# A change to a kernel

A Trainium2 kernel in Tile. Each change is traced through the code before it is run; then its result is given, and at the end why.

## The inputs

From the reference program:

~~~python
kernel_name = 'mk_recurrent_d4_jaxref_r8_c793d5'
~~~

The reference program's inputs, by name, type and shape:

~~~text
L0_attn_x: float32 [8, 512, 128]
L0_attn_Wq: float32 [128, 128]
L0_attn_bq: float32 [128]
L0_attn_Wk: float32 [128, 128]
L0_attn_bk: float32 [128]
L0_attn_Wv: float32 [128, 128]
L0_attn_bv: float32 [128]
L0_attn_Wo: float32 [128, 128]
L0_attn_bo: float32 [128]
L0_ffn_qweights: int32 [6, 128, 128]
L0_ffn_scales: float32 [6, 128, 8]
L0_ffn_biases: float32 [6, 128]
L0_ffn_lora_a: float32 [6, 32, 128]
L0_ffn_lora_b: float32 [6, 128, 32]
L0_ffn_ln_gamma: float32 [3, 128]
L0_ffn_ln_beta: float32 [3, 128]
L1_attn_Wk: float32 [128, 128]
L1_attn_Wv: float32 [128, 128]
L1_attn_Wr: float32 [128, 128]
L1_attn_Wo: float32 [128, 128]
L1_attn_time_decay: float32 [128]
L1_attn_time_first: float32 [128]
L1_attn_time_mix_key: float32 [128]
L1_attn_time_mix_value: float32 [128]
L1_attn_time_mix_receptance: float32 [128]
L1_ffn_router_w: float32 [8, 128]
L1_ffn_expert_bias: float32 [8]
L1_ffn_w1: float32 [8, 256, 128]
L1_ffn_w3: float32 [8, 256, 128]
L1_ffn_w2: float32 [8, 128, 256]
L1_ffn_sw1: float32 [2, 256, 128]
L1_ffn_sw3: float32 [2, 256, 128]
L1_ffn_sw2: float32 [2, 128, 256]
L2_attn_wq: float32 [128, 128]
L2_attn_wk: float32 [128, 128]
L2_attn_wv: float32 [128, 128]
L2_attn_wgq: float32 [128, 64]
L2_attn_wgk: float32 [128, 64]
L2_attn_wgv: float32 [128, 64]
L2_attn_r_out_w: float32 [64, 128]
L2_attn_gate_local_w: float32 [16, 8]
L2_attn_gate_remote_w: float32 [16, 8]
L2_attn_w_out: float32 [128, 128]
L2_ffn_theta: float32 [128, 128]
L2_ffn_phi: float32 [128, 128]
L2_ffn_theta_noise: float32 [128, 128]
L2_ffn_phi_noise: float32 [128, 128]
L3_attn_Wq: float32 [128, 2048]
L3_attn_Wk: float32 [128, 2048]
L3_attn_Wv: float32 [128, 2048]
L3_attn_Wo: float32 [2048, 128]
L3_attn_omega: float32 [16, 32]
L3_attn_mu_raw: float32 [16]
L3_attn_sigma_raw: float32 [16]
L3_attn_eta_raw: float32 [16]
L3_attn_gamma_raw: float32 [16]
L3_attn_tau: float32 [16]
L3_attn_nu_raw: float32 [16]
L3_ffn_ln_gamma: float32 [128]
L3_ffn_ln_beta: float32 [128]
L3_ffn_mu: float32 [128, 16, 16]
L3_ffn_scale: float32 [1]
L3_ffn_w1: float32 [16, 128, 32]
L3_ffn_b1: float32 [16, 32]
L3_ffn_w2: float32 [16, 32, 128]
L3_ffn_b2: float32 [16, 128]
~~~

## The kernel

This version passes the check below. Parts that the changes do not touch are left out, as marked.

~~~python
import math
from contextlib import ExitStack
import concourse.bass as bass
import concourse.tile as tile
from concourse import mybir
from concourse.bass import ts
from concourse.masks import make_identity
F32 = mybir.dt.float32
I32 = mybir.dt.int32
AF = mybir.ActivationFunctionType
ALU = mybir.AluOpType
AX = mybir.AxisListType
PSUM = bass.MemoryType.PSUM
P = 128
B = 8
S = 512
NT = B * S
TB = 512
NTB = NT // TB
NTILE = NT // P
NEG = -1.0e30
EPS = 1e-5
class Net:
    def __init__(self, ctx, tc, ins):
        self.tc = tc
        self.nc = nc = tc.nc
        self.ins = ins
        cp = ctx.enter_context(tc.tile_pool(name="consts", bufs=1))
        self.cp = cp
        self.ident = cp.tile([P, P], F32, tag="ident", name="ident")
        make_identity(nc, self.ident)
        self.ones = cp.tile([P, P], F32, tag="ones", name="ones")
        nc.gpsimd.memset(self.ones, 1.0)
        self.inv_d = cp.tile([P, 1], F32, tag="inv_d", name="inv_d")
        nc.gpsimd.memset(self.inv_d, 1.0 / P)
        self.neg_half = cp.tile([P, 1], F32, tag="neg_half", name="neg_half")
        nc.gpsimd.memset(self.neg_half, -0.5)
        self.cmat = cp.tile([P, P], F32, tag="cmat", name="cmat")
        nc.vector.tensor_scalar(self.cmat, self.ident, -1.0 / P, None, ALU.add)
        self.hm = cp.tile([P, 16], F32, tag="hm", name="hm")
        nc.gpsimd.memset(self.hm, 1.0)
        nc.gpsimd.affine_select(
            out=self.hm, in_=self.hm, compare_op=ALU.is_ge, fill=0.0,
            base=0, pattern=[[-8, 16]], channel_multiplier=1,
        )
# ... lines 46 to 51 stand in the diff
        t = pool.tile(list(src.shape), src.dtype, tag=name, name=name)
        (engine or self.nc.sync).dma_start(t, src)
        return t
    def in_order(self, engine):
        tc = self.tc
        class Ordered:
            def __getattr__(self, name):
                op = getattr(engine, name)
                def call(*args, **kwargs):
                    ins = op(*args, **kwargs)
                    tc.keep_in_program_order(ins)
                    return ins
                return call
        return Ordered()
    def token_sums(self, stat, t, sq, col):
        for k in range(TB // P):
            self.nc.tensor.matmul(
                stat[:, 4 * t + k : 4 * t + k + 1], lhsT=sq[:, ts(k, P)], rhs=col,
                start=True, stop=True,
            )
    def over_rows(self, ps, r, t):
        for k in range(TB // P):
            self.nc.tensor.matmul(
                ps[:, ts(k, P)],
                lhsT=r[:, 4 * t + k : 4 * t + k + 1].to_broadcast([P, P]),
                rhs=self.ident, start=True, stop=True,
            )
    def inv_std(self, pool, stat):
        n = stat.shape[1]
        var = pool.tile([P, n], F32, tag="var", name="var")
        self.nc.vector.tensor_scalar(var, stat, EPS, None, ALU.add)
        r = pool.tile([P, n], F32, tag="rstd", name="rstd")
        self.nc.gpsimd.tensor_tensor(r, var, self.neg_half.to_broadcast([P, n]), ALU.pow)
        return r
    def layer_norm(self, x, xn, gamma=None, beta=None):
        nc, tc = self.nc, self.tc
        with tc.tile_pool(name="ln_s", bufs=3) as sp, tc.tile_pool(
            name="ln_p", bufs=5, space=PSUM
        ) as pp, tc.tile_pool(name="ln_st", bufs=1, space=PSUM) as stp:
            stat = stp.tile([P, NTILE], F32, tag="stat", name="stat")
            def sums(g):
                st = stat[:, 8 * g : 8 * g + 8]
                for t in range(2):
                    cols = ts(2 * g + t, TB)
                    ps = pp.tile([P, TB], F32, tag="ps", name="ps")
                    nc.tensor.matmul(ps, lhsT=self.cmat, rhs=x[:, cols], start=True, stop=True)
                    nc.vector.tensor_copy(xn[:, cols], ps)
                    sq = sp.tile([P, TB], F32, tag="sq", name="sq")
                    nc.scalar.activation(sq, ps, AF.Square)
                    self.token_sums(st, t, sq, self.inv_d)
                return self.inv_std(sp, st)
            def scaled(g, r):
                for t in range(2):
                    cols = ts(2 * g + t, TB)
                    ps = pp.tile([P, TB], F32, tag="ps", name="ps")
                    self.over_rows(ps, r, t)
                    nc.vector.tensor_tensor(xn[:, cols], xn[:, cols], ps, ALU.mult)
                    if gamma is not None:
                        nc.vector.tensor_scalar(
                            xn[:, cols], xn[:, cols], gamma, beta, ALU.mult, ALU.add
                        )
            last = None
            for g in range(NTB // 2):
                r = sums(g)
                if last is not None:
                    scaled(*last)
                last = (g, r)
            scaled(*last)
    def gated_add(self, x, s, g, t, pool):
        nc = self.nc
        sg = pool.tile([P, TB], F32, tag="sg", name="sg")
        nc.scalar.activation(sg, g, AF.Silu)
        pr = pool.tile([P, TB], F32, tag="pr", name="pr")
        nc.vector.tensor_tensor(pr, s[:, ts(t, TB)], sg, ALU.mult)
        nc.gpsimd.tensor_tensor(x[:, ts(t, TB)], x[:, ts(t, TB)], pr, ALU.add)
    def softmax_exp(self, pool, ps, scale, mask, H, K):
        nc = self.nc
        s = pool.tile([P, H, K], F32, tag="sm_s", name="sm_s")
        nc.vector.scalar_tensor_tensor(
            s, ps, scale, mask.unsqueeze(1).to_broadcast([P, H, K]), ALU.mult, ALU.add
        )
        mx = pool.tile([P, H], F32, tag="sm_m", name="sm_m")
        nc.vector.tensor_reduce(mx, s, AX.X, ALU.max)
        nc.gpsimd.tensor_tensor(
            s, s, mx.unsqueeze(2).to_broadcast([P, H, K]), ALU.subtract
        )
        e = pool.tile([P, H, K], F32, tag="sm_e", name="sm_e")
        nc.scalar.activation(e, s, AF.Exp)
        return e
    def window_mask(self, m, W, first):
        nc = self.nc
        nc.gpsimd.memset(m, 0.0)
        for i in range(P // W):
            q = m[i * W : (i + 1) * W, :]
            if first and i == 0:
                nc.gpsimd.affine_select(
                    out=q, in_=q, compare_op=ALU.is_ge, fill=NEG,
                    base=0, pattern=[[-1, 2 * W]], channel_multiplier=1,
                )
                continue
            nc.gpsimd.affine_select(
                out=q, in_=q, compare_op=ALU.is_ge, fill=NEG,
                base=W, pattern=[[-1, 2 * W]], channel_multiplier=1,
            )
            nc.gpsimd.affine_select(
                out=q, in_=q, compare_op=ALU.is_ge, fill=NEG,
                base=-1, pattern=[[1, 2 * W]], channel_multiplier=-1,
            )
def l0_attention(net, xn, s_out):
    nc, tc = net.nc, net.tc
    W, H, HD = 64, 16, 8
    AHEAD = 3
    scale = HD**-0.5
    with ExitStack() as st:
        p1 = st.enter_context(tc.tile_pool(name="a0_1", bufs=1))
        p2 = st.enter_context(tc.tile_pool(name="a0_2", bufs=2))
        p3 = st.enter_context(tc.tile_pool(name="a0_3", bufs=3))
        p5 = st.enter_context(tc.tile_pool(name="a0_5", bufs=AHEAD + 1))
        p_sc = st.enter_context(tc.tile_pool(name="a0_sc", bufs=2, space=PSUM))
        p_t = st.enter_context(tc.tile_pool(name="a0_t", bufs=3, space=PSUM))
        p_av = st.enter_context(tc.tile_pool(name="a0_av", bufs=1, space=PSUM))
        w = net.load(p1, "a0_w")
        bias = net.load(p1, "a0_b")
        masks = []
        for first in (True, False):
# ... lines 177 to 182 stand in the diff
            nc.gpsimd.memset(vw, 1.0)
            vws.append(vw)
        sums = p_av.tile([P, 2, H, HD + 1], F32, tag="av", name="av")
        pe, dve, act, pool = (
            net.in_order(e) for e in (nc.tensor, nc.vector, nc.scalar, nc.gpsimd)
        )
        q, kb, ot = {}, {}, {}
        def project(b):
# ... lines 191 to 210 stand in the diff
            vw = vws[b % 2]
            for w0, n in ((0, 4), (4, 3)):
                ps = p_t.tile([P, 4, P], F32, tag="t", name="ps_v")
                for i in range(n):
                    c0 = b * S + (w0 + i) * W
                    pe.matmul(
# ... lines 217 to 246 stand in the diff
                ALU.mult, ALU.add,
            )
            mx = p5.tile([P, 8], F32, tag="mx", name="mx")
            dve.tensor_reduce(mx, e[u], AX.X, ALU.max)
            pool.tensor_tensor(
                e[u], e[u], mx.unsqueeze(2).to_broadcast([P, 8, 2 * W]), ALU.subtract
            )
        def turned(u):
            pts = []
            for g in range(2):
                tp = p_t.tile([P, 4, P], F32, tag="t", name="tp")
                for j in range(4):
                    pe.transpose(tp[:, j, :], e[u][:, 4 * g + j, :], net.ident)
                pt = p3.tile([P, 4, P], F32, tag="pt", name="pt")
                act.copy(pt, tp)
                pts.append(pt)
            return pts
        def weigh(u, pts):
            b, m, hh = u // U, u // 2 % 4, u % 2
            for g in range(2):
                for j in range(4):
                    h = 8 * hh + 4 * g + j
                    for i in range(2):
                        pe.matmul(
                            sums[i * W : (i + 1) * W, m % 2, h, :],
                            lhsT=pts[g][:, j, ts(i, W)],
                            rhs=vws[b % 2][:, max(2 * m + i - 1, 0), h, :],
                            start=True, stop=True,
                        )
        def norm(u):
            av = sums[:, u // 2 % 2]
            rec = p3.tile([P, H], F32, tag="rec", name="rec")
            dve.reciprocal(rec, av[:, :, HD])
            o = p3.tile([P, H, HD], F32, tag="o", name="o")
            dve.tensor_tensor(
                o, av[:, :, 0:HD], rec.unsqueeze(2).to_broadcast([P, H, HD]), ALU.mult
            )
            return o
        def out_rows(u, o):
            b, m = u // U, u // 2 % 4
            tp = p_t.tile([P, 4, P], F32, tag="t", name="tpo")
            pe.transpose(tp[:, 0, :], o.rearrange("p h d -> p (h d)"), net.ident)
            if m == 0:
                ot[b] = p2.tile([P, S], F32, tag="ot", name="ot")
            act.activation(ot[b][:, ts(m, P)], tp[:, 0, :], AF.Identity, bias=bias[:, 2:3])
        def finish(b):
            ps = p_t.tile([P, S], F32, tag="t", name="ps_o")
            pe.matmul(ps, lhsT=w[:, 3, :], rhs=ot[b], start=True, stop=True)
            dve.tensor_scalar(s_out[:, ts(b, S)], ps, bias[:, 3:4], None, ALU.add)
        N = B * U
        for _ in project(0):
            pass
        for u in range(AHEAD):
            scores(u)
        act.activation(e[0], e[0], AF.Exp)
        act.activation(e[1], e[1], AF.Exp)
        todo = iter(())
        for u in range(N + 2):
            if u < N and u % U == 0 and u // U + 1 < B:
                todo = project(u // U + 1)
            ended = u >= 1 and u <= N and u % 2 == 0
            if u < N:
                pts = turned(u)
            if ended:
                o = norm(u - 1)
# ... lines 312 to 322 left out
def l0_ffn(net, x, xn, s):
    nc, tc = net.nc, net.tc
    with ExitStack() as st:
        p1 = st.enter_context(tc.tile_pool(name="f0_1", bufs=1))
# ... lines 327 to 333 left out
        bias = net.load(p1, "f0_b")
        gb = net.load(p1, "f0_g")
        sc = p1.tile([P, 6, P], F32, tag="sc", name="sc")
        for g in range(8):
            nc.sync.dma_start(
                sc[16 * g : 16 * g + 16, :, :].rearrange("p a b -> p (a b)"),
# ... lines 340 to 344 left out
        nc.vector.tensor_tensor(wt, wt, sc, ALU.mult)
        for i in range(6):
            ps = pp.tile([P, TB], F32, tag="ps", name="ps_l")
# ... lines 348 to 351 left out
        for blk in range(3):
            w0 = wt[:, 2 * blk, :]
            mean = p3.tile([P, 1], F32, tag="mean", name="mean")
            nc.vector.tensor_reduce(mean, w0, AX.X, ALU.add)
            nc.vector.tensor_scalar(mean, mean, 1.0 / P, None, ALU.mult)
            nc.vector.tensor_scalar(w0, w0, mean, None, ALU.subtract)
        ps = pp.tile([P, TB], F32, tag="ps", name="ps_b")
        nc.tensor.matmul(ps[:, 0:6], lhsT=net.cmat, rhs=bias, start=True, stop=True)
# ... lines 360 to 363 left out
        def feed(g):
            cols = slice(2 * g * TB, 2 * g * TB + 2 * TB)
            h = hs[:, cols]
            for blk in range(3):
# ... lines 368 to 371 left out
                for t in range(2):
                    ps = pp.tile([P, TB], F32, tag="ps", name="ps_0")
# ... lines 374 to 380 left out
                    nc.scalar.activation(sq, ps, AF.Square, bias=bc[:, i0 : i0 + 1])
                    net.token_sums(stat, t, sq, net.inv_d)
                r = net.inv_std(p3, stat)
                yield
                for t in range(2):
                    ps = pp.tile([P, TB], F32, tag="ps", name="ps_r")
                    net.over_rows(ps, r, t)
                    nc.vector.tensor_tensor(c[:, ts(t, TB)], c[:, ts(t, TB)], ps, ALU.mult)
                nc.scalar.activation(
                    c, c, AF.Gelu, bias=gb[:, 3 + blk : 4 + blk], scale=gb[:, blk : blk + 1]
                )
                yield
                for t in range(2):
                    ps = pp.tile([P, TB], F32, tag="ps", name="ps_1")
# ... lines 395 to 397 left out
                    nc.vector.scalar_tensor_tensor(
                        h[:, ts(t, TB)], ps, bias[:, i1 : i1 + 1], src[:, ts(t, TB)],
                        ALU.add, ALU.add,
                    )
                yield
        live = []
        for g in range(NTB // 2):
            live.append(feed(g))
# ... lines 406 to 410 left out
def l1_layer(net, x, xn, s_out):
    nc, tc = net.nc, net.tc
    with ExitStack() as st:
        experts = L1Experts(net, st)
        p1 = st.enter_context(tc.tile_pool(name="a1_1", bufs=1))
        p2 = st.enter_context(tc.tile_pool(name="a1_2", bufs=2))
# ... lines 417 to 436 left out
            ps = pp.tile([P, S], F32, tag="ps", name="ps_mix")
# ... lines 438 to 449 left out
        for i in range(2):
            row = []
            for nm, v in (("mx", -1e38), ("num", 0.0), ("den", 0.0)):
                a = p1.tile([P, S + 1], F32, tag=f"{nm}{i}", name=f"{nm}{i}")
                nc.gpsimd.memset(a[:, 0:1], v)
                row.append(a)
            states.append(row)
        def work(tag):
            return p2.tile([P, S], F32, tag=tag, name=tag)
        def attend(b):
            mx, num, den = states[b % 2]
            k, v = work("k"), work("v")
            nc.scalar.copy(k, mixed(0, b))
            nc.scalar.copy(v, mixed(1, b))
            nc.vector.tensor_tensor_scan(
                mx[:, 1 : S + 1], td.to_broadcast([P, S]), k, -1e38, ALU.add, ALU.max
# ... lines 466 to 468 left out
            ex = p2.tile([P, 4, S], F32, tag="ex", name="ex")
# ... lines 470 to 489 left out
            ps = pp.tile([P, S], F32, tag="ps", name="ps_o")
            nc.tensor.matmul(ps, lhsT=w[:, 3, :], rhs=up, start=True, stop=True)
            nc.scalar.copy(s_out[:, ts(b, S)], ps)
# ... lines 493 to 495 left out
class L1Experts:
    E, NE, NH = 8, 10, 2
    def __init__(self, net, st):
        nc, tc = net.nc, net.tc
        self.net = net
        self.p1 = p1 = st.enter_context(tc.tile_pool(name="f1_1", bufs=1))
        self.p2 = st.enter_context(tc.tile_pool(name="f1_2", bufs=2))
# ... lines 503 to 517 left out
    def route(self, xn):
        net, nc, tc, p1, E = self.net, self.net.nc, self.net.tc, self.p1, self.E
# ... lines 520 to 524 left out
        def per_e(a):
            return a.unsqueeze(2).to_broadcast(shp)
        lg = big("lg")
        with tc.tile_pool(name="f1_lg", bufs=1, space=PSUM) as plg:
# ... lines 529 to 533 left out
            nc.vector.tensor_tensor(lg, ps, self.eb.unsqueeze(1).to_broadcast(shp), ALU.add)
        def first_max(a, n):
            m, oh, fr = small(f"m{n}"), big(f"oh{n}"), small(f"fr{n}")
            nc.vector.tensor_reduce(m, a, AX.X, ALU.max)
            nc.vector.tensor_tensor(oh, a, per_e(m), ALU.is_equal)
            nc.vector.tensor_tensor(oh, oh, self.rev.unsqueeze(1).to_broadcast(shp), ALU.mult)
            nc.vector.tensor_reduce(fr, oh, AX.X, ALU.max)
# ... lines 541 to 543 left out
        lg2 = big("lg2")
        nc.vector.scalar_tensor_tensor(lg2, oh1, NEG, lg, ALU.mult, ALU.add)
        m2, oh2 = first_max(lg2, 2)
        g1, g2 = small("g1"), small("g2")
        nc.vector.tensor_tensor(g2, m2, m1, ALU.subtract)
        nc.scalar.activation(g2, g2, AF.Exp)
        nc.vector.tensor_scalar(g1, g2, 1.0, None, ALU.add)
        nc.vector.reciprocal(g1, g1)
        nc.vector.tensor_tensor(g2, g2, g1, ALU.mult)
        nc.vector.tensor_tensor(oh1, oh1, per_e(g1), ALU.mult)
        nc.vector.tensor_tensor(oh2, oh2, per_e(g2), ALU.mult)
        cw = big("cw")
        nc.vector.tensor_tensor(cw, oh1, oh2, ALU.add)
        with tc.tile_pool(name="f1_c", bufs=2, space=PSUM) as p_c:
            for t in range(NTB):
                pc = p_c.tile([P, TB], F32, tag="c", name="ps_cwt")
                for k in range(4):
                    nc.tensor.transpose(pc[0:E, ts(k, P)], cw[:, 4 * t + k, :], net.ident)
                cwt = self.p2.tile([E, TB], F32, tag="cwt", name="cwt")
                nc.vector.tensor_copy(cwt, pc[0:E, :])
                nc.sync.dma_start(self.cwd[t], cwt)
    def open_psum(self, st):
        tc = self.net.tc
        self.p_a = st.enter_context(tc.tile_pool(name="f1_a", bufs=2, space=PSUM))
        self.p_b = st.enter_context(tc.tile_pool(name="f1_b", bufs=2, space=PSUM))
        self.p_y = st.enter_context(tc.tile_pool(name="f1_y", bufs=2, space=PSUM))
    def block(self, x, xn, s, t):
        net, nc, E, NE, NH = self.net, self.net.nc, self.E, self.NE, self.NH
        p3 = self.p3
        cbs = []
        for e in range(E):
            cb = self.pcb.tile([P, TB], F32, tag="cb", name="cb")
            nc.sync.dma_start(cb, self.cwd[t][e].partition_broadcast(P))
            cbs.append(cb)
        xt = xn[:, ts(t, TB)]
        acc = self.p_y.tile([P, TB], F32, tag="y", name="acc")
        for e in range(NE):
            xs = xt
            if e < E:
                xs = cbs[e]
                nc.vector.tensor_tensor(xs, xt, xs, ALU.mult)
            for j in range(NH):
                pa = self.p_a.tile([P, TB], F32, tag="a", name="pa")
                nc.tensor.matmul(
                    pa, lhsT=self.w1[:, e, ts(j, P)], rhs=xt, start=True, stop=True
                )
                pb = self.p_b.tile([P, TB], F32, tag="b", name="pb")
                nc.tensor.matmul(
                    pb, lhsT=self.w3[:, e, ts(j, P)], rhs=xs, start=True, stop=True
                )
                a = p3.tile([P, TB], F32, tag="a", name="a")
                nc.scalar.activation(a, pa, AF.Silu)
                h = p3.tile([P, TB], F32, tag="h", name="h")
                nc.vector.tensor_tensor(h, a, pb, ALU.mult)
                nc.tensor.matmul(
                    acc, lhsT=self.w2[:, e, j, :], rhs=h,
                    start=(e == 0 and j == 0), stop=(e == NE - 1 and j == NH - 1),
                )
        net.gated_add(x, s, acc, t, self.p2)
def l2_attention(net, xn, s_out):
    nc, tc = net.nc, net.tc
    W, H, HD = 32, 16, 8
    LH, LD, NL, CH = 8, 64, 64, 8
    AHEAD = 3
    scale = 1.0 / math.sqrt(HD)
# ... lines 609 to 615 stand in the diff
        p_t = st.enter_context(tc.tile_pool(name="a2_t", bufs=3, space=PSUM))
        p_av = st.enter_context(tc.tile_pool(name="a2_av", bufs=1, space=PSUM))
        w = net.load(p1, "a2_w")
        wg = net.load(p1, "a2_g")
        wr = net.load(p1, "a2_r")
        gate = net.load(p1, "a2_gate")
        wo = net.load(p1, "a2_o")
        gm = p1.tile([P, 2, H, HD], F32, tag="gm", name="gm")
        for i in range(2):
            nc.vector.tensor_scalar(
                gm[:, i, :, :], net.hm.unsqueeze(2).to_broadcast([P, H, HD]),
                gate[:, i : i + 1], None, ALU.mult,
            )
        masks = []
        for first in (True, False):
            m = p1.tile([P, 2 * W], F32, tag=f"mask{first}", name=f"mask{first}")
            net.window_mask(m, W, first)
            masks.append(m)
        lmask = p1.tile([P, S // P, NL], F32, tag="lmask", name="lmask")
        nc.gpsimd.memset(lmask, 0.0)
        nc.gpsimd.affine_select(
            out=lmask, in_=lmask, compare_op=ALU.is_ge, fill=NEG,
            base=0, pattern=[[P, S // P], [-CH, NL]], channel_multiplier=1,
        )
        half = p1.tile([P, 2], F32, tag="half", name="half")
        nc.gpsimd.memset(half, 0.0)
        nc.gpsimd.memset(half[0:64, 0:1], 1.0)
        nc.gpsimd.memset(half[64:128, 1:2], 1.0)
        vws, gvs = [], []
        for i in range(2):
            vw = p1.tile([P, 15 * H // 2, 2, HD + 1], F32, tag=f"vw{i}", name=f"vw{i}")
            nc.vector.tensor_copy(
                vw, half.unsqueeze(1).unsqueeze(3).to_broadcast([P, 15 * H // 2, 2, HD + 1])
            )
            vws.append(vw)
            gv = p1.tile([P, LH // 2, 2, HD + 1], F32, tag=f"gv{i}", name=f"gv{i}")
            nc.vector.tensor_copy(
                gv, half.unsqueeze(1).unsqueeze(3).to_broadcast([P, LH // 2, 2, HD + 1])
            )
            gvs.append(gv)
        sums = p_av.tile([P, 2, H + LH, HD + 1], F32, tag="av", name="av")
        pe, dve, act, pool = (
            net.in_order(e) for e in (nc.tensor, nc.vector, nc.scalar, nc.gpsimd)
        )
        q, kb, gq, gkb, gates, lt, rt, rr = ({} for _ in range(8))
        def psum(name):
            return p_t.tile([P, S], F32, tag="t", name=name)
        def sb(tag, rows=P, pool=p2):
            return pool.tile([rows, S], F32, tag=tag, name=tag)
        def by_halves(out, ps, n):
            dve.tensor_tensor(
                out,
                ps.rearrange("p (n i d) -> p n i d", i=2, d=HD),
                half.unsqueeze(1).unsqueeze(3).to_broadcast([P, n, 2, HD]),
                ALU.mult,
            )
        def project(b):
# ... lines 673 to 692 stand in the diff
            act.copy(q[b], ps)
            yield
            xp = p2.tile([P, NL], F32, tag="xp", name="xp")
            dve.tensor_reduce(xp, xb.rearrange("p (n c) -> p n c", c=CH), AX.X, ALU.add)
            dve.tensor_scalar(xp, xp, 1.0 / CH, None, ALU.mult)
            ps = psum("ps_gq")
# ... lines 699 to 706 stand in the diff
            for half_at in (0, 64):
                pe.matmul(
                    ps[half_at : half_at + NL, NL : NL + LD], lhsT=xp, rhs=wg[:, 2, :],
                    start=True, stop=True,
                )
            gkb[b] = p2.tile([LD, LH, NL], F32, tag="gkb", name="gkb")
            dve.tensor_tensor(
                gkb[b],
                ps[0:LD, 0:NL].unsqueeze(1).to_broadcast([LD, LH, NL]),
                net.hm[0:LD, 0:LH].unsqueeze(2).to_broadcast([LD, LH, NL]),
                ALU.mult,
            )
            by_halves(gvs[b % 2][:, :, :, 0:HD], ps[:, NL : NL + LD], LH // 2)
            yield
            for w0 in range(0, 15, 4):
                n = min(4, 15 - w0)
                ps = psum("ps_v")
                for i in range(n):
                    c0 = b * S + (w0 + i) * W
                    for half_at in (0, 64):
                        pe.matmul(
                            ps[half_at : half_at + 2 * W, ts(i, P)],
                            lhsT=xn[:, c0 : c0 + 2 * W], rhs=w[:, 2, :],
                            start=True, stop=True,
                        )
                by_halves(
                    vws[b % 2][:, 8 * w0 : 8 * (w0 + n), :, 0:HD], ps[:, 0 : n * P], 8 * n
                )
                yield
            gates[b] = []
            for i in range(2):
                ps = psum("ps_g")
                pe.matmul(
                    ps, lhsT=gm[:, i, :, :].rearrange("p h d -> p (h d)"), rhs=q[b],
                    start=True, stop=True,
                )
                g = sb(f"gate{i}")
                act.activation(g, ps, AF.Sigmoid)
                gates[b].append(g)
                yield
        U = 6
        e = {}
        def scores(u):
            b, m0, hh = u // U, u // 3 % 2 * 2, u % 3
            sc = p_sc.tile([P, 2, 8, 2 * W], F32, tag="sc", name="sc")
            for d in range(2):
                m = m0 + d
                if hh == 2:
                    pe.matmul(
# ... lines 756 to 767 stand in the diff
                mask = lmask[:, m0 + d, :] if hh == 2 else masks[min(m0 + d, 1)]
                dve.scalar_tensor_tensor(
                    e[u][:, d], sc[:, d], scale,
                    mask.unsqueeze(1).to_broadcast([P, 8, 2 * W]), ALU.mult, ALU.add,
                )
            a = e[u].rearrange("p m h k -> p (m h) k")
            mx = p5.tile([P, 16], F32, tag="mx", name="mx")
            dve.tensor_reduce(mx, a, AX.X, ALU.max)
            pool.tensor_tensor(
                a, a, mx.unsqueeze(2).to_broadcast([P, 16, 2 * W]), ALU.subtract
            )
        def turned(u):
            pts = []
            for d in range(2):
                tp = p_t.tile([P, 4, P], F32, tag="t", name="tp")
                for j in range(4):
                    pe.transpose(
                        tp[:, j, :],
                        e[u][:, d, 2 * j : 2 * j + 2, :].rearrange("p h k -> p (h k)"),
                        net.ident,
                    )
                pt = p3.tile([P, 4, P], F32, tag="pt", name="pt")
                act.copy(pt, tp)
                pts.append(pt)
            return pts
        def weigh(u, pts):
            b, m0, hh = u // U, u // 3 % 2 * 2, u % 3
            for d in range(2):
                for j in range(4):
                    h = 8 * hh + 2 * j
                    if hh == 2:
                        pe.matmul(
                            sums[:, d, h : h + 2, :], lhsT=pts[d][:, j, :],
                            rhs=gvs[b % 2][:, j, :, :], start=True, stop=True,
                        )
                        continue
                    for i in range(4):
                        w0 = max(4 * (m0 + d) + i - 1, 0)
                        pe.matmul(
                            sums[i * W : (i + 1) * W, d, h : h + 2, :],
                            lhsT=pts[d][:, j, ts(i, W)],
                            rhs=vws[b % 2][:, 8 * w0 + 4 * hh + j, :, :],
                            start=True, stop=True,
                        )
        def norm():
            rec = p3.tile([P, 2, H + LH], F32, tag="rec", name="rec")
            dve.reciprocal(rec, sums[:, :, :, HD])
            o = p3.tile([P, 2, (H + LH) * HD], F32, tag="o", name="o")
            for d in range(2):
                dve.tensor_tensor(
                    o[:, d].rearrange("p (h d) -> p h d", d=HD), sums[:, d, :, 0:HD],
                    rec[:, d].unsqueeze(2).to_broadcast([P, H + LH, HD]), ALU.mult,
                )
            return o
        def out_rows(u, o):
            b, m0 = u // U, u // 3 % 2 * 2
            if m0 == 0:
                lt[b], rt[b] = sb("lt"), sb("rt", LD)
            tp = p_t.tile([P, 2, 2, P], F32, tag="t", name="tpo")
            for d in range(2):
                pe.transpose(tp[:, 0, d, :], o[:, d, 0:P], net.ident)
                pe.transpose(tp[0:LD, 1, d, :], o[:, d, P : P + LD], net.ident)
            cols = slice(m0 * P, m0 * P + 2 * P)
            dve.tensor_tensor(
                lt[b][:, cols], gates[b][0][:, cols],
                tp[:, 0].rearrange("p d q -> p (d q)"), ALU.mult,
            )
            act.copy(rt[b][:, cols], tp[0:LD, 1].rearrange("p d q -> p (d q)"))
        def finish(b):
            ps = psum("ps_r")
            pe.matmul(ps, lhsT=wr, rhs=rt[b], start=True, stop=True)
            rr[b] = sb("rr")
            dve.tensor_tensor(rr[b], gates[b][1], ps, ALU.mult)
            pool.tensor_tensor(rr[b], rr[b], lt[b], ALU.add)
            yield
            ps = psum("ps_o")
            pe.matmul(ps, lhsT=wo, rhs=rr[b], start=True, stop=True)
            act.copy(s_out[:, ts(b, S)], ps)
            yield
# ... lines 847 to 887 left out
def cosine(nc, out, ang, half_pi):
    nc.vector.scalar_tensor_tensor(out, ang, -1.0, ang, ALU.mult, ALU.max)
    nc.scalar.activation(out, out, AF.Sin, bias=half_pi, scale=-1.0)
def l2_ffn(net, x, xn, s):
    nc, tc = net.nc, net.tc
    with ExitStack() as st:
        p1 = st.enter_context(tc.tile_pool(name="f2_1", bufs=1))
# ... lines 895 to 906 left out
        for t in range(NTB):
            sqs = []
            for i in range(2):
                ps = pp.tile([P, TB], F32, tag="ps", name="ps")
# ... lines 911 to 915 left out
                sqs.append(sq)
# ... lines 917 to 921 left out
def l3_attention(net, xn, s_out):
    nc, tc = net.nc, net.tc
    H, DH = 16, 64
    NQ = S // P
    PK = P * NQ * (NQ + 1) // 2
# ... lines 927 to 929 left out
    with ExitStack() as st:
        p1 = st.enter_context(tc.tile_pool(name="a3_1", bufs=1))
        pw = st.enter_context(tc.tile_pool(name="a3_w", bufs=2))
        p2 = st.enter_context(tc.tile_pool(name="a3_2", bufs=2))
        p3 = st.enter_context(tc.tile_pool(name="a3_3", bufs=3))
        par = p1.tile([P, 6, H], F32, tag="par", name="par")
# ... lines 936 to 938 left out
        sp = p1.tile([P, 4, H], F32, tag="sp", name="sp")
# ... lines 940 to 942 left out
        nc.scalar.activation(sp, sp, AF.Ln, bias=net.ones[:, 0:1])
        nc.vector.scalar_tensor_tensor(sp, raw, 0.0, sp, ALU.max, ALU.add)
        sig2, eta2, gam2, nu = (sp[:, i, :] for i in range(4))
        def vec(tag):
            return p1.tile([P, H], F32, tag=tag, name=tag)
        mu, nmu, v_e2, v_0, coef = vec("mu"), vec("nmu"), vec("v_e2"), vec("v_0"), vec("coef")
        nc.scalar.activation(mu, par[:, 0, :], AF.Exp, scale=-1.0)
# ... lines 950 to 969 left out
        with tc.tile_pool(name="a3_t", bufs=1) as pt_:
# ... lines 971 to 981 left out
        nc.vector.tensor_copy(
            selc,
            net.ident.rearrange("p (a d) -> p a d", d=32).unsqueeze(2).to_broadcast([P, 4, 4, 32]),
# ... lines 985 to 991 left out
        with tc.tile_pool(name="a3_d", bufs=1) as pd:
            di = pd.tile([P, PK], I32, tag="di", name="di")
            for i in range(NQ):
                cols = slice(off[i], off[i] + w[i])
# ... lines 996 to 1002 left out
        p_s = st.enter_context(tc.tile_pool(name="a3_s", bufs=1, space=PSUM))
# ... lines 1004 to 1011 left out
        class Tables:
            def __init__(self, h):
                self.h, self.hs = h, slice(h, h + 1)
# ... lines 1015 to 1027 left out
            def products(self):
# ... lines 1029 to 1031 left out
                act.copy(self.wvo, ps[:, 0:P])
                for nm, sel, src in (("ct", selc, cos), ("sn", sels, sin)):
# ... lines 1034 to 1040 left out
                    act.copy(t, ps)
# ... lines 1042 to 1051 left out
            def bias(self):
# ... lines 1053 to 1057 left out
        class Pair:
            def __init__(self, n):
                self.h, self.b = 2 * n // B, 2 * n % B
                self.hs = slice(self.h, self.h + 1)
                self.xb = [xn[:, ts(self.b + x, S)] for x in range(2)]
                self.ps, self.r, self.sq = {}, {}, {}
                self.kn, self.qn, self.ek, self.sc = {}, {}, {}, {}
# ... lines 1065 to 1071 left out
            def rotate(self, x):
                ps = self.ps[x]
                ct, sn = (
                    t.unsqueeze(1).to_broadcast([P, 2, S])
# ... lines 1076 to 1082 left out
                r = self.r[x] = p2.tile([P, 2, S], F32, tag="r", name="r")
# ... lines 1084 to 1102 left out
            def key_lengths(self, x):
                kn = p2.tile([P, S], F32, tag="kn", name="kn")
                act.activation(kn, self.kn[x], AF.Identity, bias=k_0[:, self.hs])
                self.kn[x] = kn
            def key_terms(self, x):
                self.ek[x] = p2.tile([P, PK], F32, tag="ek", name="ek")
# ... lines 1109 to 1117 left out
            def scores(self, x):
                sc = self.sc[x] = p_s.tile([P, 3 * S], F32, tag="s", name="sc")
                for i in ORDER:
                    pe.matmul(
                        tile_of(sc, i), lhsT=self.r[x][:, 1, ts(i, P)],
                        rhs=self.r[x][:, 0, 0 : w[i]], start=True, stop=True,
                    )
            def halved(self, x):
                sc = self.sc[x][:, 0:PK]
                dve.scalar_tensor_tensor(sc, sc, -2.0, self.ek[x], ALU.mult, ALU.add)
            def scaled(self, x):
                sc = self.sc[x][:, 0:PK]
                dve.tensor_tensor(sc, sc, self.tables.E, ALU.mult)
            def distances(self, x):
                if x == 0:
                    self.y = p2.tile([P, 2, PK], F32, tag="y", name="y")
                for i in ORDER:
                    dve.scalar_tensor_tensor(
                        tile_of(self.y[:, x], i), tile_of(self.sc[x], i),
# ... lines 1137 to 1142 left out
            def logits(self):
                G = self.tables.G.unsqueeze(1).to_broadcast([P, 2, PK])
                dve.scalar_tensor_tensor(self.y, self.y, coef[:, self.hs], G, ALU.mult, ALU.add)
                self.mx = p2.tile([P, NQ, 2], F32, tag="mx", name="mx")
                self.sm = p2.tile([P, 2, NQ], F32, tag="sm", name="sm")
            def maxima(self, i):
                dve.tensor_reduce(
                    self.mx[:, i, :], tile_of(self.y, i), AX.X, ALU.max, negate=True
                )
            def exps(self, x, i):
# ... lines 1153 to 1155 left out
                act.activation(
                    yi, yi, AF.Exp, bias=self.mx[:, i, x : x + 1],
# ... lines 1158 to 1168 left out
            def keep_values(self, x):
                u = p2.tile([P, NQ, P], F32, tag="u", name="u")
                act.copy(u, self.u[x])
# ... lines 1172 to 1177 left out
            def keep(self, x, part):
                at, n, _ = banks[part]
                if x not in self.at:
                    self.at[x] = p2.tile([P, PK], F32, tag="at", name="at")
                act.copy(self.at[x][:, at : at + n], self.tp[x, part][:, 0:n])
# ... lines 1183 to 1191 left out
            def normalise(self, x):
                into = acc[:, self.b + x]
                o = self.o[x] = (
                    into if self.h == 0 else p2.tile([P, NQ, P], F32, tag="o", name="o")
                )
                if x == 0:
                    r = self.sm[:, x].unsqueeze(2).to_broadcast([P, NQ, P])
                    dve.tensor_tensor(o, self.po[x], r, ALU.mult)
                    return
                for i in ORDER:
                    act.activation(
                        o[:, i, :], self.po[x][:, i, :], AF.Copy, scale=self.sm[:, x, i : i + 1]
# ... lines 1204 to 1208 left out
            def finish(self, x):
# ... lines 1210 to 1212 left out
                act.copy(s_out[:, ts(self.b + x, S)], tp)
        N = H * B // 2
        tables, pairs = {}, {}
        def tables_step(t, part):
            h, k = 2 * t // B + 1, t % (B // 2)
            if t < 0 or h >= H:
# ... lines 1219 to 1231 left out
            elif k == 3 and part == "d":
                tables[h].bias()
        T = tables[0] = Tables(0)
        for part in (T.decay, T.exp, T.squares, T.variances, T.log, T.bias, T.products):
# ... lines 1236 to 1251 left out
        for t in range(-2, N + 3):
# ... lines 1253 to 1263 left out
            if done and done.h == H - 1:
                done.finish(0)
                done.finish(1)
def l3_ffn(net, x, xn, s, out=None):
# ... lines 1268 to 1270 left out
    with ExitStack() as st:
        p1 = st.enter_context(tc.tile_pool(name="f3_1", bufs=1))
        p2 = st.enter_context(tc.tile_pool(name="f3_2", bufs=2))
# ... lines 1274 to 1284 left out
        with tc.tile_pool(name="f3_n", bufs=1, space=PSUM) as pn:
            sq = p2.tile([P, ES], F32, tag="sqm", name="sqm")
# ... lines 1287 to 1289 left out
            nrm = p2.tile([P, ES], F32, tag="nrm", name="nrm")
# ... lines 1291 to 1294 left out
            stat = pn.tile([P, NTILE], F32, tag="st", name="ps_st")
            for t in range(NTB):
                sq = p2.tile([P, TB], F32, tag="sq", name="sq")
# ... lines 1298 to 1305 left out
        with tc.tile_pool(name="f3_l", bufs=2, space=PSUM) as p_l, tc.tile_pool(
            name="f3_t", bufs=2, space=PSUM
        ) as p_t, tc.tile_pool(name="f3_d", bufs=2, space=PSUM) as p_d:
            for b in range(B):
                zt = p2.tile([P, 4, P], F32, tag="zt", name="zt")
# ... lines 1311 to 1314 left out
                nc.scalar.copy(zt, pz)
                for k in range(4):
# ... lines 1317 to 1319 left out
                    l = p2.tile([P, ES], F32, tag="l", name="l")
# ... lines 1321 to 1323 left out
                    mx = p2.tile([P, 2], F32, tag="mx", name="mx")
                    nc.vector.tensor_reduce(mx[:, 0:1], l, AX.X, ALU.max, negate=True)
                    e = p2.tile([P, ES], F32, tag="e", name="e")
                    nc.scalar.activation(
                        e, l, AF.Exp, bias=mx[:, 0:1], accum_out=mx[:, 1:2]
# ... lines 1329 to 1334 left out
                    nc.scalar.copy(comb[:, b, :, ts(k, P)], pt[:, 0:2, :])
                dx = p2.tile([P, 2, 2], F32, tag="dx", name="dx")
                dd = p2.tile([P, 2, S], F32, tag="dd", name="dd")
                nc.vector.tensor_reduce(dx[:, 0, :], lt, AX.X, ALU.max, negate=True)
                for c in range(2):
                    nc.scalar.activation(
                        dd[:, c, :], lt[:, c, :], AF.Exp, bias=dx[:, 0, c : c + 1],
# ... lines 1342 to 1348 left out
                dn = p2.tile([P, 4, 2, P], F32, tag="dn", name="dn")
# ... lines 1350 to 1360 left out
                nc.scalar.copy(slot[:, b, :], ps)
        hid = p1.tile([P, 4, P], F32, tag="hid", name="hid")
        so = p1.tile([P, B, E, SL], F32, tag="so", name="so")
        with tc.tile_pool(name="f3_h", bufs=1, space=PSUM) as p_h, tc.tile_pool(
            name="f3_e", bufs=4, space=PSUM
        ) as p_e:
# ... lines 1367 to 1373 left out
            for g in range(4):
                nc.scalar.activation(
                    hid[:, g, :], ph[:, g, :], AF.Gelu, bias=b1[:, g : g + 1]
# ... lines 1377 to 1390 left out
        with tc.tile_pool(name="f3_o", bufs=2, space=PSUM) as p_o, tc.tile_pool(
            name="f3_ot", bufs=2, space=PSUM
        ) as p_t:
            for b in range(B):
# ... lines 1395 to 1397 left out
                sb = p2.tile([P, 2, P], F32, tag="sb", name="sb")
                nc.vector.tensor_copy(sb, pt)
                ps = p_o.tile([P, S], F32, tag="o", name="ps_o")
                for c in range(2):
                    nc.tensor.matmul(
                        ps, lhsT=sb[:, c, :], rhs=comb[:, b, c, :], start=(c == 0), stop=(c == 1)
                    )
                net.gated_add(x, s, ps, b, p2)
# ... lines 1406 to 1415 left out
        net = Net(ctx, tc, ins)
# ... lines 1417 to 1432 left out
def layouts(i):
# ... lines 1434 to 1441 left out
    a["a0_w"] = stack([l0 + "W" + n for n in "qkvo"], 1, True)
# ... lines 1443 to 1449 left out
    a["a1_w"] = stack([l1 + "W" + n for n in "kvro"])
# ... lines 1451 to 1467 left out
    for n in "qk":
        w = i[l3 + "W" + n].reshape(P, 2, 16, 64).transpose(0, 2, 1, 3)
# ... lines 1470 to 1478 left out
    a["f3_scale"] = i[f3 + "scale"]
# ... lines 1480 to 1499 left out
~~~

## The check

Each version is built for the chip and then run in the instruction-level simulator with its race detector on. The run must end, and the outputs must be finite and agree with the reference within bounds. A version can fail by a data race, a semaphore race, a deadlock, NaN or inf, wrong values, a read of memory that it has not written, or a refusal by the build. The simulator fills memory that was never written with NaN and refuses most reads of bytes that still belong to an earlier tile. Tile gives a tile its slot at its first write; tiles of one tag take their slots in the order in which the code first writes them, while other ready work may be reordered; a deadlock over slots is found when the kernel is built. The race detector takes semaphore waits and drains, with what follows from them, as order. Queue order serves between TensorE's matmuls and transposes, except in the row-tile case below; on another engine it does not order a compute instruction's write after an earlier compute instruction's read, whatever the distance. It also counts as data races, when nothing orders them, two engines on one PSUM bank and 32-partition quadrant, reads included; two matmuls from different row tiles of one tiling mode into one bank and quadrant; and two Pool instructions in which different Q7 cores both read or both write the same 16 partitions, the cores being counted from each operand's start partition. A wait on an engine's compute instruction covers its earlier compute instructions. Most reads of SBUF or PSUM bytes last written under another tensor's name are refused, padding included.

## Change 1, to the kernel above

~~~diff
--- before.py
+++ after.py
@@ -46,6 +46,10 @@
         nc.gpsimd.affine_select(
             out=self.hm, in_=self.hm, compare_op=ALU.is_ge, fill=0.0,
             base=7, pattern=[[8, 16]], channel_multiplier=-1,
+        )
+        self.hm4 = cp.tile([P, 4], F32, tag="hm4", name="hm4")
+        nc.vector.tensor_reduce(
+            self.hm4, self.hm.rearrange("p (g c) -> p c g", c=4), AX.X, ALU.add
         )
     def load(self, pool, name, engine=None):
         src = self.ins[name]
@@ -177,6 +181,8 @@
             m = p1.tile([P, 2 * W], F32, tag=f"mask{first}", name=f"mask{first}")
             net.window_mask(m, W, first)
             masks.append(m)
+        kbias = p1.tile([P, 4], F32, tag="kbias", name="kbias")
+        nc.vector.tensor_scalar(kbias, net.hm4, bias[:, 1:2], None, ALU.mult)
         vws = []
         for i in range(2):
             vw = p1.tile([P, 7, H, HD + 1], F32, tag=f"vw{i}", name=f"vw{i}")
@@ -191,20 +197,16 @@
             xb = xn[:, ts(b, S)]
             ps = p_t.tile([P, S], F32, tag="t", name="ps_k")
             pe.matmul(ps, lhsT=w[:, 1, :], rhs=xb, start=True, stop=True)
-            k = p2.tile([P, S], F32, tag="k", name="k")
-            act.activation(k, ps, AF.Identity, bias=bias[:, 1:2])
-            kb[b] = p2.tile([P, H, S], F32, tag="kb", name="kb")
+            kb[b] = p2.tile([P, 4, S], F32, tag="kb", name="kb")
+            for c in range(4):
+                hm, hb = net.hm4[:, c : c + 1], kbias[:, c : c + 1]
+                if c % 2:
+                    act.activation(kb[b][:, c, :], ps, AF.Identity, scale=hm, bias=hb)
+                else:
+                    dve.tensor_scalar(kb[b][:, c, :], ps, hm, hb, ALU.mult, ALU.add)
             yield
-            def by_head(h0):
-                for h in range(h0, h0 + 4):
-                    hm = net.hm[:, h : h + 1]
-                    if h % 2:
-                        act.activation(kb[b][:, h, :], k, AF.Copy, scale=hm)
-                    else:
-                        dve.tensor_scalar(kb[b][:, h, :], k, hm, None, ALU.mult)
             ps = p_t.tile([P, S], F32, tag="t", name="ps_q")
             pe.matmul(ps, lhsT=w[:, 0, :], rhs=xb, start=True, stop=True)
-            by_head(0)
             q[b] = p2.tile([P, S], F32, tag="q", name="q")
             act.activation(q[b], ps, AF.Identity, bias=bias[:, 0:1])
             yield
@@ -217,30 +219,26 @@
                         ps[:, i, :], lhsT=xn[:, c0 : c0 + P], rhs=w[:, 2, :],
                         start=True, stop=True,
                     )
-                by_head(4 if w0 == 0 else 8)
                 act.copy(
                     vw[:, w0 : w0 + n, :, 0:HD],
                     ps[:, 0:n, :].rearrange("p n (h d) -> p n h d", d=HD),
                 )
                 yield
-            by_head(12)
-            yield
         U = 8
         e = {}
         def scores(u):
             b, m, hh = u // U, u // 2 % 4, u % 2
             sc = p_sc.tile([P, 8, 2 * W], F32, tag="sc", name="sc")
-            for c in range(2):
-                for i in range(2):
-                    n = 2 * m + i
-                    w0 = max(n - 1, 0) * W
-                    h0 = 8 * hh + 4 * c
-                    pe.matmul(
-                        sc[i * W : (i + 1) * W, 4 * c : 4 * c + 4, :],
-                        lhsT=q[b][:, ts(n, W)],
-                        rhs=kb[b][:, h0 : h0 + 4, w0 : w0 + 2 * W],
-                        start=True, stop=True,
-                    )
+            for c, i in ((0, 0), (1, 1), (0, 1), (1, 0)):
+                n = 2 * m + i
+                w0 = max(n - 1, 0) * W
+                rows = slice(64 * hh + 32 * c, 64 * hh + 32 * c + 32)
+                pe.matmul(
+                    sc[i * W : (i + 1) * W, 4 * c : 4 * c + 4, :],
+                    lhsT=q[b][rows, ts(n, W)],
+                    rhs=kb[b][rows, :, w0 : w0 + 2 * W],
+                    start=True, stop=True,
+                )
             e[u] = p5.tile([P, 8, 2 * W], F32, tag="e", name="e")
             dve.scalar_tensor_tensor(
                 e[u], sc, scale, masks[min(m, 1)].unsqueeze(1).to_broadcast([P, 8, 2 * W]),
@@ -609,7 +607,7 @@
     with ExitStack() as st:
         p1 = st.enter_context(tc.tile_pool(name="a2_1", bufs=1))
         p2 = st.enter_context(tc.tile_pool(name="a2_2", bufs=2))
-        kbp = st.enter_context(tc.tile_pool(name="a2_kb", bufs=3))
+        kbp = st.enter_context(tc.tile_pool(name="a2_kb", bufs=2))
         p3 = st.enter_context(tc.tile_pool(name="a2_3", bufs=3))
         p5 = st.enter_context(tc.tile_pool(name="a2_5", bufs=AHEAD + 1))
         p_sc = st.enter_context(tc.tile_pool(name="a2_sc", bufs=2, space=PSUM))
@@ -673,20 +671,14 @@
             xb = xn[:, ts(b, S)]
             ps = psum("ps_k")
             pe.matmul(ps, lhsT=w[:, 1, :], rhs=xb, start=True, stop=True)
-            k = sb("k")
-            act.copy(k, ps)
-            kb[b] = []
-            def by_head(hh):
-                kh = kbp.tile([P, 8, S], F32, tag="kb", name="kb")
-                for h in range(8):
-                    hm = net.hm[:, 8 * hh + h : 8 * hh + h + 1]
-                    if h % 2:
-                        act.activation(kh[:, h, :], k, AF.Copy, scale=hm)
-                    else:
-                        dve.tensor_scalar(kh[:, h, :], k, hm, None, ALU.mult)
-                kb[b].append(kh)
+            kb[b] = kbp.tile([P, 4, S], F32, tag="kb", name="kb")
+            for c in range(4):
+                hm = net.hm4[:, c : c + 1]
+                if c % 2:
+                    act.activation(kb[b][:, c, :], ps, AF.Copy, scale=hm)
+                else:
+                    dve.tensor_scalar(kb[b][:, c, :], ps, hm, None, ALU.mult)
             yield
-            by_head(0)
             ps = psum("ps_q")
             pe.matmul(ps, lhsT=w[:, 0, :], rhs=xb, start=True, stop=True)
             q[b] = sb("q")
@@ -699,8 +691,6 @@
             pe.matmul(ps[0:LD, :], lhsT=wg[:, 0, :], rhs=xb, start=True, stop=True)
             gq[b] = sb("gq", LD)
             act.copy(gq[b], ps[0:LD, :])
-            yield
-            by_head(1)
             yield
             ps = psum("ps_gk")
             pe.matmul(ps[0:LD, 0:NL], lhsT=wg[:, 1, :], rhs=xp, start=True, stop=True)
@@ -756,12 +746,16 @@
                         sc[:, d], lhsT=gq[b][:, ts(m, P)], rhs=gkb[b], start=True, stop=True
                     )
                     continue
-                for i in range(4):
+                for k in range(8):
+                    i, c = k % 4, (k + k // 4) % 2
                     n = 4 * m + i
                     w0 = max(n - 1, 0) * W
+                    rows = slice(64 * hh + 32 * c, 64 * hh + 32 * c + 32)
                     pe.matmul(
-                        sc[i * W : (i + 1) * W, d], lhsT=q[b][:, ts(n, W)],
-                        rhs=kb[b][hh][:, :, w0 : w0 + 2 * W], start=True, stop=True,
+                        sc[i * W : (i + 1) * W, d, 4 * c : 4 * c + 4, :],
+                        lhsT=q[b][rows, ts(n, W)],
+                        rhs=kb[b][rows, :, w0 : w0 + 2 * W],
+                        start=True, stop=True,
                     )
             e[u] = p5.tile([P, 2, 8, 2 * W], F32, tag="e", name="e")
             for d in range(2):
~~~

### Trace

1. The hunks, in order.
- Net init: new const tile `hm4` [128, 4], a VectorE reduce of `hm`.
- l0 setup: new `kbias` [128, 4] in `p1`, from `hm4` and `bias[:, 1:2]`.
- l0 `project`: `k` and `by_head` go; `kb[b]` shrinks from [P, 16, S] to [P, 4, S]; four ops (dve, act, dve, act) read PSUM `ps_k` directly.
- l0 `project` tail: the `by_head` calls and one `yield` go.
- l0 `scores`: four matmuls with 32-row operands at `rows`, in order (0,0), (1,1), (0,1), (1,0), into `sc`.
- l2 pool `a2_kb`: bufs 3 to 2.
- l2 `project`: one `kb[b]` [P, 4, S] per batch, from `ps_k`; `by_head` and one `yield` go.
- l2 `scores`: eight 32-row matmuls per `d` into `sc[.., d, 4c:4c+4, :]`.

2. What does `hm4` hold? The first select keeps p − 8h ≥ 0 and the second keeps 7 + 8h − p ≥ 0, so `hm[p, h]` is 1 for h = p // 8. The view `"p (g c) -> p c g", c=4` sets h = 4g + c and sums over g, so `hm4[p, c]` is 1 where (p // 8) % 4 = c. The reduce writes all four columns before any layer reads them. It runs on VectorE along the free axis, from SBUF to SBUF, which is legal.

3. Are the l0 values the same? Before, `kb[:, h]` was (ps + bias) · hm[:, h]. Now `kb[:, c]` is ps · hm4[:, c] + bias · hm4[:, c], with `kbias = hm4 * bias[:, 1:2]`. The ScalarE form computes func(scale · in + bias), which matches the VectorE mult-then-add. `bias` is loaded above the `kbias` line.
For hh = 1, c = 0, `rows` is 64:96, which holds heads 8 to 11. Within those rows, slot j of `kb` keeps rows 64 + 8j to 71 + 8j, which is head 8 + j. The output goes to `sc[.., 0 + j, :]`, and `weigh` reads it as `h = 8 * hh + 4 * g + j` = 8 + j. For hh = 1, c = 1, rows 96:128 give heads 12 to 15 at slots 4 to 7. The four (c, i) pairs cover all of `sc`. The values agree.

4. Do the two engines collide on `ps_k`? dve and act both read one bank on all four quadrants, and reads count as a race. Tile serialises accesses by two different engines to one bank of a tensor, so semaphore waits chain dve, act, dve, act. Both operand forms are legal: one PSUM tensor input each, with fp32 [P, 1] pointer scalars in SBUF. The four writes to `kb[b][:, c, :]` are disjoint.

5. l0 `scores`, banks. `sc` is [P, 8, 128] fp32, 4096 bytes per partition, two banks. Slots 0 to 3 fill bytes 0 to 2047 (bank A) and slots 4 to 7 fill bank B. For u = 0 (hh = 0):
- (c0, i0): rows 0:32, bank A, partitions 0 to 63.
- (c1, i1): rows 32:64, bank B, partitions 64 to 127.
- (c0, i1): rows 0:32, bank A, partitions 64 to 127.
- (c1, i0): rows 32:64, bank B, partitions 0 to 63.
Each bank sees one row tile per `sc`. For u = 1 the rows are 64:96 and 96:128, in the other slot of `a0_sc` (bufs 2). For u = 2 the first slot returns with rows 0:32 and 32:64 again, after `dve.scalar_tensor_tensor(e[u], sc, ...)` of u = 0 has released it through a wait. The last trip, u = 63, has hh = 1 and follows the same pattern. Each output is 512 columns, one bank. The start partitions 0, 32, 64 and 96 are the positions that the Trainium skill, TensorE: Matmul & The Clock Gate, allows, and `lhsT` and `rhs` share `rows`. l0 has no row-tile conflict.

6. l2 `scores`, banks. `sc` is `[P, 2, 8, 2 * W]` with W = 32: 2 × 8 × 64 × 4 = 4096 bytes. Each `d` takes 8 × 64 × 4 = 2048 bytes, one whole bank. Within it, c = 0 is bytes 0 to 1023 and c = 1 is bytes 1024 to 2047, so both values of c lie in the same bank. The loop `i, c = k % 4, (k + k // 4) % 2` for u = 0, d = 0 (hh = 0):
- k0: i0, c0, rows 0:32, quadrant 0.
- k1: i1, c1, rows 32:64, quadrant 1.
- k2: i2, c0, rows 0:32, quadrant 2.
- k3: i3, c1, rows 32:64, quadrant 3.
- k4: i0, c = 5 % 2 = 1, rows 32:64, quadrant 0.
- k5: i1, c = 6 % 2 = 0, rows 0:32, quadrant 1.
- k6: i2, c1, rows 32:64, quadrant 2.
- k7: i3, c0, rows 0:32, quadrant 3.

7. Is k0 ordered with k4? Both are 32-row by 32-column matmuls, one tiling mode. k0 comes from row tile 0 and k4 from row tile 32, and both write bank d, quadrant 0. The Trainium skill, PSUM — Partial Sum Buffer, says different row tiles cannot use one bank at the same time and that software must synchronise them. It records a collision error for such writes into one bank and quadrant. Their byte ranges are disjoint, so no data dependency joins them, and Tile gives two TensorE instructions only queue order. `keep_in_program_order` fixes the issue order, which the check does not accept across row tiles. No wait or drain stands between k0 and k4: `q[b]` and `kb[b]` are complete before k0, and the three matmuls in between are not a wait. The same holds for k1/k5, k2/k6 and k3/k7, for both `d`, and for hh = 1 with rows 64:96 and 96:128. The old matmul used all 128 rows of `q[b][:, ts(n, W)]`, once per quadrant, so it had no such pair. This is a data race on the first l2 `scores` call.

8. l2 values. Rows 64hh + 32c hold heads 8hh + 4c to 8hh + 4c + 3, which land at slots 4c + j, as the old `kb[b][hh]` placed head 8hh + h at slot h. Every matmul has `start=True, stop=True`, so k4 clearing the written-bits of k0's quadrant loses no sum. The arithmetic is unchanged.

9. Slots. `a2_kb` now gives one tile per batch with two slots. `kb[b + 2]` needs `kb[b]` released, that is, all scores of batch b done, and `q[b]` in `p2` (bufs 2) has that same lifetime. In l0, `project(b + 1)` starts at `u % U == 0` of batch b, when the scores of batch b − 1 have long been issued, so two slots suffice. The l2 driver loop and the lines that step `todo` are left out. The removed `yield`s shorten `project`, so its writes can only come earlier in the stepping. SBUF use falls: `kb` goes from 32 KiB to 8 KiB per slot in l0 and from 16 KiB × 3 to 8 KiB × 2 in l2. PSUM pools are unchanged.

10. Weighing. The masks, the biases and the head indices close in steps 2, 3 and 8. l0 keeps one row tile per bank, and the shared PSUM reads are serialised. No space or operand refusal follows from the printed lines. The fault that remains is in l2 `scores`, where two row tiles write the same bank and quadrant with only queue order between them, on every schedule. The forecast is a data race, reported when layer 2 attention first runs `scores` with hh below 2.

Verdict before the run: it fails with a data race (chance of passing: 7 in 100).

### Result

The version failed with a data race.

~~~text
PsumBankConflict: PSUM bank conflict (core 0): PE WRITE(sc_6686) and the earlier PE WRITE(sc_6686) both use PSUM bank 0, partitions 0-31, and nothing orders them: the earlier instruction is PE instruction #3006 and engine PE is only synchronized with PE instructions through #2997. PSUM collision: two Tensor Engine matmuls from different row tiles (stationary operands at SBUF partitions 0 and 32, tiling mode 32x32) write the same PSUM bank quadrant (partitions 0-31 and 0-31) without ordering. The PE array runs different row tiles of one tiling mode concurrently; on trn2 this is NRT error 1004 (PSUM_COLLISION) at 4 or more fp32 columns per matmul and silently wrong sums at 1-2 columns.
Prior Instruction I-6687 :  PE Matmult wait:S[DMAHW0_49]>=208 out=[dt.float32@sc_6686_set:[[1024, 32], [1, 256]]] in=[dt.float32@kb_6617_set:[[2048, 32], [512, 4], [1, 64]], dt.float32@q_6624_set:[[512, 32], [1, 32]]] start_tensor_calc=True stop_tensor_calc=True tile_size=(32, 32) tile_position=(0, 0) 
Current Instruction I-6691 :  PE Matmult out=[dt.float32@sc_6686_set+256:[[1024, 32], [1, 256]]] in=[dt.float32@kb_6617_set+65536:[[2048, 32], [512, 4], [1, 64]], dt.float32@q_6624_set+16384:[[512, 32], [1, 32]]] start_tensor_calc=True stop_tensor_calc=True tile_size=(32, 32) tile_position=(32, 0) 
~~~

## Trying a fix

Step 7 found it: I-6687 and I-6691 are k0 and k4, from row tiles 0 and 32, in bank 0, partitions 0-31; `sc_6686_set+256` is c = 1. A repair must keep each bank to one row tile; letting c choose the bank does so without waits.

~~~diff
--- before.py
+++ after.py
@@ -753,5 +753,5 @@
                     rows = slice(64 * hh + 32 * c, 64 * hh + 32 * c + 32)
                     pe.matmul(
-                        sc[i * W : (i + 1) * W, d, 4 * c : 4 * c + 4, :],
+                        sc[i * W : (i + 1) * W, c, 4 * d : 4 * d + 4, :],
                         lhsT=q[b][rows, ts(n, W)],
                         rhs=kb[b][rows, :, w0 : w0 + 2 * W],
@@ -761,8 +761,11 @@
             for d in range(2):
                 mask = lmask[:, m0 + d, :] if hh == 2 else masks[min(m0 + d, 1)]
-                dve.scalar_tensor_tensor(
-                    e[u][:, d], sc[:, d], scale,
-                    mask.unsqueeze(1).to_broadcast([P, 8, 2 * W]), ALU.mult, ALU.add,
-                )
+                for c in range(2):
+                    i, j = (d, c) if hh == 2 else (c, d)
+                    dve.scalar_tensor_tensor(
+                        e[u][:, d, 4 * c : 4 * c + 4, :], sc[:, i, 4 * j : 4 * j + 4, :],
+                        scale, mask.unsqueeze(1).to_broadcast([P, 4, 2 * W]),
+                        ALU.mult, ALU.add,
+                    )
             a = e[u].rearrange("p m h k -> p (m h) k")
             mx = p5.tile([P, 16], F32, tag="mx", name="mx")
~~~

For hh below 2, bank c now receives only rows 64hh + 32c, for both d; slot reuse waits for the VectorE reads. The hh = 2 matmul keeps bank d, and the reads swap indices accordingly, so `e` keeps its head order. Each d now takes two reads of four heads with the same mask. Tile sizes are unchanged. The remaining risk is a later fault that the first race hid, likely small because layer 0 ran through. Chance of passing: 88 in 100.

The patched version passed the check.

The run confirms that giving each `c` its own bank ends the collision in l2 `scores`, and that nothing behind it fails in the simulator; the patched version was not run on a chip. It cures the fault. It gives up the single VectorE read per `d`: each trip now issues four `scalar_tensor_tensor` calls in place of two. "A repair must keep each bank to one row tile" is too strong: a wait between the two matmuls, or one row tile per bank and quadrant, would also do. l0 needs no mending.

## Why change 1 failed

The rule that decides the case stands in the check and in the Trainium skill, PSUM — Partial Sum Buffer: different row tiles of one tiling mode may not write one bank and quadrant unsynchronised. Before the change each of these matmuls used all 128 rows of `q[b][:, ts(n, W)]`, a single row tile, so queue order was enough.

On a chip (not run), overlapping writes of 256 columns would raise error 1004.

The trace in hindsight. The forecast was right. Steps 6 and 7 decided it, and both hold. Step 9 rested on left-out driver loops, and step 4 on the scheduler serialising VectorE and ScalarE reads of `ps_k`. The patched version keeps `a2_kb` at bufs 2, the shared `ps_k` reads and the l0 `scores` order, and it passed, which settles those doubts for the simulator. The trace named no second fault, and the run showed none.

To carry over. When a matmul is split into operand slices of fewer rows, compute the byte range and bank of each output slice and check that no two row tiles of one tiling mode write the same bank and quadrant without a wait or a drain between them. Repeat the sum for each layer, since a smaller `W` can put into one bank what lay in two elsewhere.
